# A change to a kernel

A Trainium2 kernel in raw Bass. Each change is traced through the code before it is run; then its result is given, and at the end why.

## The inputs

The reference program's inputs, by name, type and shape:

~~~text
x: float32 [8, 112, 512]
ctx_2048: float32 [8, 375, 512]
L0_attn_W_K: float32 [16, 128, 512]
L0_attn_W_Q: float32 [16, 128, 512]
L0_attn_W_V: float32 [16, 128, 512]
L0_attn_W_O: float32 [512, 2048]
L0_xattn_Wq: float32 [512, 512]
L0_xattn_Wk: float32 [512, 512]
L0_xattn_Wv: float32 [512, 512]
L0_ffn_gate_w: float32 [8, 512]
L0_ffn_expert_gate: float32 [8, 352, 512]
L0_ffn_expert_up: float32 [8, 352, 512]
L0_ffn_expert_down: float32 [8, 512, 352]
L0_ffn_shared_gate: float32 [704, 512]
L0_ffn_shared_up: float32 [704, 512]
L0_ffn_shared_down: float32 [512, 704]
~~~

## The kernel

This version passes the check below. Parts that the changes do not touch are left out, as marked.

~~~python
from contextlib import ExitStack
import concourse.bass as bass
from concourse import mybir
F32 = mybir.dt.float32
F32R = mybir.dt.float32r
U32 = mybir.dt.uint32
ALU = mybir.AluOpType
ACT = mybir.ActivationFunctionType
X = mybir.AxisListType.X
NB, T, D, NT = 8, 112, 512, 896
HT = NT // 2
KC = 4
NH, DH = 16, 128
M, MC, MS = 375, 3, 125
XH = 16
VW = 34
NE, NI = 8, 352
NS = 6
BS = 256
NBLK = (2 * NT + NE * (BS - 1)) // BS
IC = ((0, 128), (128, 128), (256, 96))
WE = KC * 2 * NI + 3 * D
class Queue:
    def __init__(self, name, sem):
        self.name, self.sem, self.n, self.ops, self.met = name, sem, 0, [], {}
    def needs(self, *tokens):
        for t in tokens:
            if t is None:
                continue
            if isinstance(t, list):
                self.needs(*t)
                continue
            key, sem, value = t
            if self.met.get(key, 0) < value:
                self.met[key] = value
                self.ops.append(("wait", sem, value))
    def __call__(self, fn, *tokens, inc=True):
        self.needs(*tokens)
        if inc:
            self.n += 1
            self.ops.append(("do", fn, self.sem))
            return (self.name, self.sem, self.n)
        self.ops.append(("do", fn, None))
        return None
    def load(self, fn, lane, *tokens):
        self.needs(*tokens)
        lane[2] += 16
        self.ops.append(("dma", fn, lane[1]))
        return (lane[0], lane[1], lane[2])
    def last(self):
        return (self.name, self.sem, self.n) if self.n else None
    def play(self, eng):
        for kind, a, b in self.ops:
            if kind == "wait":
                eng.wait_ge(a, b)
            elif kind == "dma":
                a(eng).then_inc(b, 16)
            elif b is None:
                a(eng)
            else:
                a(eng).then_inc(b, 1)
def decoder_layer(nc, x_d, ctx_d, wqk_d, wv_d, wo_d, wqx_d, wkv_d, gw_d, moe_d, wexp_d, ident_d, mask_d, cst_d,
                  out_d):
    stack = ExitStack()
    with stack:
        place = [nc.sbuf_base + 63 & ~63]
        top = nc.sbuf_usable_end & ~31
        def sb(name, shape, dt):
            n = 4
            for s in shape[1:]:
                n *= s
            t = nc.alloc_sbuf_tensor_at(name, shape, dt, offset=place[0])
            place[0] += n + 31 & ~31
            assert place[0] <= top, (name, place[0], top)
            return t
        banks = [stack.enter_context(nc.psum_tensor(f"bank{i}", [128, 512], F32)) for i in range(8)]
        def queue(name):
            return Queue(name, stack.enter_context(nc.semaphore("q_" + name)))
        pe, act, dve, pool, sp = (queue(n) for n in ("pe", "act", "dve", "pool", "sp"))
        def lane(name):
            return [name, stack.enter_context(nc.semaphore("d_" + name)), 0]
        def mm(out, w, m, start, stop, *needs, inc=False):
            return pe(lambda e: e.matmul(out, w, m, start=start, stop=stop), *needs, inc=inc)
        def mm3(out, w, m, first, last, *needs, inc=False):
            mm(out, w[0], m[0], first, False, *needs)
            mm(out, w[1], m[0], False, False)
            return mm(out, w[0], m[1], False, last, inc=inc)
        def tr(out, in_, idn, *needs, inc=False):
            return pe(lambda e: e.transpose(out, in_, idn), *needs, inc=inc)
        def copy_act(out, in_, *needs):
            return act(lambda e: e.activation(out, in_, ACT.Copy), *needs)
        def copy_dve(out, in_, *needs):
            return dve(lambda e: e.tensor_copy(out, in_), *needs)
        def tt(q, out, a, b, op, *needs):
            return q(lambda e: e.tensor_tensor(out, a, b, op), *needs)
        def split(out, src, *needs, lo=None):
            th = copy_act(out[0], src, *needs)
            return tt(lo or dve, out[1], src, out[0].bitcast(F32), ALU.subtract, th)
        def pair(name, shape):
            return sb(name + "_hi", shape, F32R), sb(name + "_lo", shape, F32R)
        def at(p, *idx):
            return p[0].__getitem__(idx), p[1].__getitem__(idx)
        ident = sb("ident", [128, 128], F32)
# ... lines 104 to 117 left out
        slots_d = nc.dram_tensor("slots", (NBLK * BS, D), F32).ap()
        y_d = nc.dram_tensor("slots_out", (NBLK * BS, D), F32).ap()
        def exp_table():
            act(lambda e: e.preload_act_table_set("natural_log_exp_and_others"), inc=False)
        exp_table()
        def rsqrt_start(y, v, t, *free):
            t = act(lambda e: e.activation(y, v, ACT.Ln), t, *free)
            return act(lambda e: e.activation(y, y, ACT.Exp, scale=-0.5), t)
        def rsqrt_end(y, v, tmp, t, *free):
            t = dve(lambda e: e.scalar_tensor_tensor(tmp, y, -0.5, y, ALU.mult, ALU.mult), t, *free)
            t = tt(dve, tmp, tmp, v, ALU.mult, t)
            return dve(lambda e: e.scalar_tensor_tensor(y, tmp, 1.5, y, ALU.add, ALU.mult), t)
# ... lines 130 to 134 left out
        def ln_stats(rows, j, R, *needs):
            t = dve(lambda e: e.bn_stats(st[0:R, j, :], rows), *needs)
            t = dve(lambda e: e.bn_aggr(mv[0:R, j, :], st[0:R, j, :]), t)
            return dve(lambda e: e.tensor_scalar(ve[0:R, j:j + 1], mv[0:R, j, 1:2], 1e-5, None, ALU.add), t)
        def ln_scale(rows, j, R, t_rstd):
            i, r = n_xn[0] % xn_use[0], n_rt[0] % 2
            n_xn[0] += 1
            n_rt[0] += 1
            t = rt_free[r] = rsqrt_end(rstd[0:R, j:j + 1], ve[0:R, j:j + 1], rt[r][0:R, 0:1], t_rstd, rt_free[r])
            return i, dve(lambda e: e.tensor_scalar(xn[i][0:R, :], rows, mv[0:R, j, 0:1], rstd[0:R, j:j + 1],
                                                    ALU.subtract, ALU.mult), t, xn_free[i])
        def ln_turn(i, t, R, bank, free, x_free, at0):
            for k in range(KC):
                tp = tr(bank[:, k * R:(k + 1) * R], xn[i][0:R, k * 128:(k + 1) * 128], ident[0:R, 0:R],
                        t, t_id, free, inc=k == KC - 1)
            xn_free[i] = tp
            to = at(xT, slice(None), slice(None), slice(at0, at0 + R))
            src = bank[:, 0:KC * R].rearrange("p (k t) -> p k t", k=KC)
            return to, src, copy_act(to[0], src, tp, x_free)
        def ln_rest(to, src, t):
            return tt(dve, to[1], src, to[0].bitcast(F32), ALU.subtract, t)
        NA = 7
# ... lines 157 to 196 left out
        PJ, SB_, TB = banks[0:6], banks[4:6], banks[6:8]
# ... lines 198 to 200 left out
        def pj_next():
            i = pj_use[n_pj[0] % len(pj_use)]
            n_pj[0] += 1
            return i
        ISQ = 1.0 / float(DH) ** 0.5
        def prep_wqk(h, free):
            i = h % 2
            t = sp.load(lambda e: e.dma_start(wqk_f[i][:, :, :], wqk_d[h]), l_wqk[i], wqk_stage[i])
            t = split(at(wqk[i], slice(None)), wqk_f[i][:, :, :], t, free, lo=pool)
            wqk_stage[i] = t
            return t
        def prep_wv(p, free):
            nonlocal wv_stage
            t = sp.load(lambda e: e.dma_start(wv_f[:, :, :], wv_d[p]), l_wv, wv_stage)
            wv_stage = split(at(wv, slice(None)), wv_f[:, :, :], t, free, lo=pool)
            return wv_stage
        def prep_wo(p, free):
            nonlocal wo_stage
            t = sp.load(lambda e: e.dma_start(wo_f[:, :, :], wo_d[p]), l_wo, wo_stage)
            wo_stage = split(at(wo, slice(None)), wo_f[:, :, :], t, free, lo=pool)
            return wo_stage
        t_wqk = [None] * NH
# ... lines 223 to 252 left out
        def project_qk(h):
            w = wqk[h % 2]
            t_done = []
            for n in range(2):
                for j in range(2):
                    i = pj_next()
                    for k in range(KC):
                        t = mm3(PJ[i][:, 0:HT], at(w, slice(None), k, slice(j * 128, j * 128 + 128)),
                                at(xT, slice(None), k, slice(n * HT, n * HT + HT)), k == 0, k == KC - 1,
                                t_wqk[h], t_xT[3 * n + 3], pj_free[i], inc=k == KC - 1)
                    f = copy_act if j else copy_dve
                    pj_free[i] = f(qk[h % 2][:, j, n * HT:n * HT + HT], PJ[i][:, 0:HT], t, t_sc[h - 2] if h >= 2 else None)
                    t_done.append(pj_free[i])
            t_pj[h] = t
# ... lines 267 to 269 left out
        def project_v(p):
            t_done = []
            for b in range(0, NB, 2):
                i = pj_next()
                for c in range(2):
                    for k in range(KC):
                        t = mm3(PJ[i][0:T, c * 256:c * 256 + 256],
                                at(xT, slice(None), k, slice((b + c) * T, (b + c + 1) * T)),
                                at(wv, slice(None), k, slice(None)), k == 0, k == KC - 1,
                                t_wvp, t_xT, pj_free[i], inc=k == KC - 1)
                f = copy_act if b % 4 else copy_dve
                pj_free[i] = f(vv[p % 2][:, b:b + 2, :], PJ[i][0:T, :].rearrange("p (c n) -> p c n", c=2), t,
# ... lines 282 to 288 left out
        def scores(h):
            q = qk[h % 2]
            for g in range(2):
                for c in range(4):
                    b = 4 * g + c
                    t = mm(SB_[g][0:T, c * T:(c + 1) * T], q[:, 0, b * T:(b + 1) * T], q[:, 1, b * T:(b + 1) * T],
                           True, True, t_qk[h], s_free[g], inc=c == 3)
                t_sc[h] = t
                t = tt(dve, sm[g][:, :, :], SB_[g][0:T, 0:4 * T].rearrange("p (c t) -> p c t", c=4),
                       mask[:, :].unsqueeze(1).to_broadcast([T, 4, T]), ALU.add, t, t_mask, t_sm[g])
                s_free[g] = t
                t = dve(lambda e, g=g: e.tensor_reduce(nm[g][:, :], sm[g][:, :, :], X, ALU.max, negate=True), t)
                t = dve(lambda e, g=g: e.tensor_scalar(nm[g][:, :], nm[g][:, :], ISQ, None, ALU.mult), t)
                for c in range(4):
# ... lines 303 to 305 left out
        def normalise(h):
            for g in range(2):
                t = dve(lambda e, g=g: e.reciprocal(rc[g][:, :], rs[g][:, :]), t_sm[g])
                t_pn[g] = tt(dve, pp[g][:, :, :], pp[g][:, :, :],
                             rc[g][:, :].unsqueeze(2).to_broadcast([T, 4, T]), ALU.mult, t)
        t_pt = [None, None]
        def transpose_p(h):
            for g in range(2):
                for c in range(4):
                    t = tr(TB[g][0:T, c * T:(c + 1) * T], pp[g][:, c, :], ident[0:T, 0:T], t_pn[g], tb_free[g],
                           inc=c == 3)
                t_pt_pe[g] = t
                f = copy_act if g else copy_dve
                tb_free[g] = t_pt[g] = f(pt[g][:, :], TB[g][0:T, 0:4 * T], t, t_av[h - 1] if h else None)
        t_wo_pe = None
        t_z = None
        def weighted_v(h):
            nonlocal t_z
            o = (h % 2) * 128
            t_done = [t_z]
            for g in range(2):
                i = pj_next()
                for c in range(4):
                    t = mm(PJ[i][:, c * T:(c + 1) * T], vv[h // 2 % 2][:, 4 * g + c, o:o + 128],
                           pt[g][:, c * T:(c + 1) * T], True, True, t_pt[g], t_v[h // 2], pj_free[i], inc=c == 3)
                pj_free[i] = split(at(zT, slice(None), h % 2, slice(g * HT, g * HT + HT)), PJ[i][:, 0:HT], t, t_wo_pe)
            t_av[h] = t
            t_z = pj_free[i]
# ... lines 334 to 337 left out
        def batch_rows(b):
            r = 0
            while r < T:
                j, p = (b * T + r) // 128, (b * T + r) % 128
                n = min(T - r, 128 - p)
                t = sp.load(lambda e, r=r, j=j, p=p, n=n: e.dma_start(xs[r:r + n, b, :], xa[p:p + n, j, :]),
                            l_r[b], t_res[j])
                r += n
            t_rows[b] = t
        def project_o(p, tiles=range(NA)):
            nonlocal t_wo_pe
            for j in tiles:
                i = pj_next()
                for c in range(2):
                    t = mm3(PJ[i][:, :], at(zT, slice(None), c, slice(j * 128, (j + 1) * 128)),
                            at(wo, slice(None), c, slice(None)), c == 0, c == 1, t_z, t_wop, pj_free[i], inc=c == 1)
                pj_free[i] = t_res[j] = tt(dve, xa[:, j, :], xa[:, j, :], PJ[i][:, :], ALU.add, t, t_res[j])
            t_wo_pe = t
        t_wkv = []
        def prep_wkv(k, stage):
            t = sp.load(lambda e: e.dma_start(wv_f[:, :, :].rearrange("p a n -> p (a n)"),
                                              wkv_d[:, k * 1024:(k + 1) * 1024]), l_wx, stage)
            t_wkv.append(split(at(wkv, slice(None), k), wv_f[:, :, :].rearrange("p (a b) n -> p a (b n)", a=2),
                               t, lo=pool))
        l_cx = [lane("cx0"), lane("cx1")]
        t_ctx = {}
# ... lines 364 to 369 left out
        def ctx_load(b, m):
            n = b * MC + m
            i = n % 2
            if b < NB:
                t_ctx[b, m] = sp.load(lambda e: e.dma_start(ctx_f[i][:, :, :], ctx_d[b, m]), l_cx[i], ctx_stage[i])
        def ctx_split(b, m):
            n = b * MC + m
            i, j = n % 2, n % 4
            if b < NB:
                ctx_stage[i] = t_ctx[b, m] = split(at(ctx[j], slice(None)), ctx_f[i][:, :, :], t_ctx[b, m], ctx_use[j],
                                                   lo=pool)
        for h in range(NH - 1):
            project_qk(h + 1)
            if h + 2 < NH:
                t_wqk[h + 2] = prep_wqk(h + 2, t_pj[h])
            if h % 2 == 0 and h + 2 < NH:
                t_wvp = prep_wv(h // 2 + 1, t_vpe)
            if h == 4:
                t_clear = sp.load(lambda e: e.dma_start(
                    slots_d.rearrange("(p r) (c d) -> p (r c) d", p=128, d=128),
                    zt[:, :].unsqueeze(1).to_broadcast([128, NBLK * BS // 32, 128])), l_z, t_zt)
            if h >= 13:
                prep_wkv(3 * h - 39, t_wkv[-1] if t_wkv else wv_stage)
# ... lines 393 to 401 left out
            if h == NH - 2:
                t_wqx = split([w[:, :, :] for w in wqx], wqx_f[:, :, :], t_wqx, t_pj[NH - 1])
                ctx_load(0, 2)
                ctx_load(1, 0)
# ... lines 406 to 416 left out
        NU = 2 * NB
# ... lines 418 to 422 left out
        def sbl(name, shape, dt, where):
            n = 4
            for s in shape[1:]:
                n *= s
            t = nc.alloc_sbuf_tensor_at(name, shape, dt, offset=room[where][0])
            room[where][0] += n + 31 & ~31
            assert room[where][0] <= room[where][1], (name, room)
            return t
        def pairl(name, shape, where):
            return sbl(name + "_hi", shape, F32R, where), sbl(name + "_lo", shape, F32R, where)
# ... lines 433 to 437 left out
        ep = [pairl(f"ep{i}", [MS, 4 * T], "xa" if i < 4 else "wo") for i in range(6)]
        ee = [sbl(f"ee{i}", [MS, 4 * T], F32, w) for i, w in enumerate(("wv", "wv", "mid"))]
        oo = [sbl(f"oo{i}", [VW, 4 * T], F32, w) for i, w in enumerate(("mid", "mask"))]
        kn = sbl("kn", [MS, 256], F32, "free")
        ss = [sbl(f"ss{i}", [MS, XH], F32, "mid") for i in range(2)]
# ... lines 443 to 447 left out
        gw = pairl("gw", [128, KC, NE], "mid")
        lT = [sbl(f"lT{i}", [NE, T], F32, w) for i, w in enumerate(("wo", "mask"))]
        lg = sbl("lg", [T, NB, NE], F32, "mask")
        t_one = None
        t_zero = []
        KB, SX, AB, TX = banks[0:2], banks[2:5], banks[5], banks[6:8]
# ... lines 454 to 456 left out
        def turn(c, n):
            i = c[0] % n
            c[0] += 1
            return i
# ... lines 461 to 466 left out
        def rows_pe(u, m):
            b, hf = u // 2, u % 2
            i, r = turn(n_kb, 2), turn(n_row, 2)
            if m == kx:
                for k in range(KC):
                    t = mm3(KB[i][0:T, 0:256], at(xT, slice(None), k, slice(b * T, (b + 1) * T)),
                            at(wqx, slice(None), k, slice(hf * 256, hf * 256 + 256)), k == 0, k == KC - 1,
                            t_xT2[b], t_wqx, kb_free[i], inc=k == KC - 1)
                t_q_pe[b] = t
                rows[u, m] = [i, r, T, t]
            else:
                j = (b * MC + m) % 4
                for k in range(KC):
                    t = mm3(KB[i][0:MS, :], at(ctx[j], slice(None), k, slice(None)),
                            at(wkv, slice(None), k, hf, slice(None)), k == 0, k == KC - 1,
                            t_ctx[b, m], t_wkv, kb_free[i], inc=k == KC - 1)
                ctx_use[j] = t
                rows[u, m] = [i, r, MS, t]
        def rows_square(u, m):
            i, r, R, t = rows[u, m]
            src, to = KB[i][0:R, 0:256], kk[r][0:R, :, 0, :].bitcast(F32)
            t_s = act(lambda e: e.activation(to, src.rearrange("p (h d) -> p h d", d=16), ACT.Square), t, kk_free[r])
            t_v = t_s
            if m != kx:
                t_v = copy_act(vb[u % 2][:, m, :, 0:16], KB[i][0:MS, 256:512].rearrange("p (h d) -> p h d", d=16), t,
                               vb_free[u % 2], t_one)
            rows[u, m] += [t_s, t_v]
        def rows_sum(u, m):
            i, r, R, t, t_s, t_v = rows[u, m]
            t = dve(lambda e: e.tensor_reduce(ss[r][0:R, :], kk[r][0:R, :, 0, :].bitcast(F32), X, ALU.add), t_s)
            rows[u, m][3] = t
            if m != kx:
                vh, vl = vb[u % 2][:, m, :, 0:16], vb[u % 2][:, m, :, 16:32]
                t_vb[u] = tt(dve, vl, KB[i][0:MS, 256:512].rearrange("p (h d) -> p h d", d=16), vh.bitcast(F32),
                             ALU.subtract, t_v, vb_free[u % 2])
        def rows_root(u, m):
            i, r, R, t = rows[u, m][0:4]
            t = act(lambda e: e.activation(rr[r][0:R, :], ss[r][0:R, :], ACT.Ln, scale=1.0 / 16, bias=epsc[0:R, 0:1]),
                    t, t_eps)
            rows[u, m][3] = act(lambda e: e.activation(rr[r][0:R, :], rr[r][0:R, :], ACT.Exp, scale=-0.5), t)
        def rows_finish(u, m, between=()):
# ... lines 508 to 524 left out
            if m == kx:
                hi, lo, first = o[:, :, 0:2, :], o[:, :, 2:4, :], o[:, :, 0, :]
            else:
                o = o.rearrange("p h (a c) d -> p h a c d", c=2)
                hi, lo, first = o[:, :, :, 0, :], o[:, :, :, 1, :], kk[r][0:R, :, 0, :]
            t = copy_dve(hi, twice, t, kk_free[r])
            first2 = first.bitcast(F32).unsqueeze(2).to_broadcast([R, XH, 2, 16])
            kn_free = rows[u, m][3] = tt(pool, lo, twice, first2, ALU.subtract, t)
        def rows_turn(u, m):
            i, r, R, t = rows[u, m][0:4]
            turned = []
            s = kk[r][0:R, :, :, :].bitcast(F32).rearrange("p (g h) a d -> p g (h a d)", h=2)
            for c in range(2):
                i = turn(n_tx, 2)
                for g in range(4):
                    tp = tr(TX[i][:, g * R:(g + 1) * R], s[:, 4 * c + g, :], ident[0:R, 0:R], t, tx_free[i], inc=g == 3)
                turned.append((i, tp))
            kk_free[r] = tp
            rows[u, m] = turned, R
        def rows_copy(u, m):
            turned, R = rows.pop((u, m))
            for c, (i, tp) in enumerate(turned):
                src = TX[i][:, 0:4 * R].rearrange("p (g t) -> p g t", g=4)
                if m == kx:
                    tx_free[i] = [q(qT[u % 2][64 * o:64 * o + 64, 4 * c:4 * c + 4, o, :], src[64 * o:64 * o + 64],
                                    tp, qT_free[u % 2], t_zero) for o, q in enumerate((copy_act, copy_dve))]
                    t_qT[u] = tx_free[i]
                else:
                    tx_free[i] = copy_act(kT[u % 2][:, 4 * c:4 * c + 4, m * MS:(m + 1) * MS], src, tp, kT_free[u % 2])
                    t_kT[u] = tx_free[i]
# ... lines 555 to 560 left out
        LO_POOL = (0, 1)
        def score_pe(u, q):
            for m in range(MC):
                i = turn(n_sx, 3)
                for c in range(2):
                    t = mm(SX[i][0:MS, c * 2 * T:(c + 1) * 2 * T], kT[u % 2][:, 2 * q + c, m * MS:(m + 1) * MS],
                           qT[u % 2][:, 2 * q + c, :, :], True, True, t_kT[u], t_qT[u], sx_free[i], inc=c == 1)
                if m == MC - 1 and q == 3:
                    kT_free[u % 2] = qT_free[u % 2] = t
                e = turn(n_ee, 3)
# ... lines 571 to 574 left out
        def score_split(u, q):
            for m in range(MC):
                e, t = probs[u, q, m]
                p = turn(n_ep, 6)
                t = copy_dve(ep[p][0][:, :], ee[e][:, :], t, ep_free[p])
                t = tt(pool if m in LO_POOL else dve, ep[p][1][:, :], ee[e][:, :], ep[p][0][:, :].bitcast(F32),
                       ALU.subtract, t, ep_free[p])
                ee_free[e] = t
                probs[u, q, m] = (p, t)
        def value_pe(u, q):
            for c in range(4):
                for m in range(MC):
# ... lines 587 to 589 left out
                    mm(o, w, ep[p][0][:, c * T:(c + 1) * T], m == 0, False, t, t_vb[u], t_one, ab_free)
                    t = mm(o, w, ep[p][1][:, c * T:(c + 1) * T], False, m == MC - 1, inc=c == 3)
                    if c == 3:
                        ep_free[p] = t
# ... lines 594 to 596 left out
        def value_copy(u, q):
            nonlocal ab_free
            i = turn(n_oo, 2)
            ab_free = copy_act(oo[i][:, :], AB[0:VW, 0:4 * T], outs[u, q], oo_free[i])
            outs[u, q] = (i, ab_free)
        t_zz = done_a
        t_row2 = t_rows
        def out_pe(u, q):
            i, t = outs.pop((u, q))
            j = turn(n_sx, 3)
            for c in range(4):
                tp = tr(SX[j][0:T, c * VW:(c + 1) * VW], oo[i][:, c * T:(c + 1) * T], ident[0:VW, 0:VW], t,
                        sx_free[j], inc=c == 3)
            oo_free[i] = tp
            outs[u, q] = (j, tp)
# ... lines 612 to 622 left out
            def multiply():
                t_mul.append(tt(dve, zz[:, :, :], zz[:, :, :], zc[:, :].unsqueeze(2).to_broadcast([T, 4, 16]),
                                ALU.mult, t0, t1))
            def add():
                nonlocal t_zz
                t_zz = t_row2[b] = tt(dve, row, row, zz[:, :, :], ALU.add, t_mul[0], t_row2[b], t_ln[b])
# ... lines 629 to 662 left out
        def gate(b, part):
            i = b % 2
            j = turn(n_tx, 2)
            if part == 5:
                for k in range(KC):
                    t = mm3(TX[j][0:NE, 0:T], at(gw, slice(None), k, slice(None)),
                            at(xT, slice(None), k, slice(b * T, (b + 1) * T)), k == 0, k == KC - 1,
                            t_xT3[b], t_gw, tx_free[j], inc=k == KC - 1)
                tx_free[j] = t_lg[b] = copy_act(lT[i][:, :], TX[j][0:NE, 0:T], t, t_lT[i])
            else:
                t = t_lT[i] = tr(TX[j][0:T, 0:NE], lT[i][:, :], ident[0:NE, 0:NE], t_lg[b], tx_free[j], inc=True)
                tx_free[j] = t_lg[b] = copy_dve(lg[:, b, :], TX[j][0:T, 0:NE], t, done_a)
        ahead = [(0, 0), (0, 1)]
        def step(new, mid, old, quad, nxt, prev, norm, first):
            def project():
                if new and new not in ahead:
                    rows_pe(*new)
            boundary = nxt and nxt[1] == 0
            if first:
                project()
            if mid:
                rows_sum(*mid)
                rows_root(*mid)
            if mid and first:
                rows_finish(*mid)
            if old:
                rows_turn(*old)
                if first or boundary:
                    rows_copy(*old)
            if norm and norm[2] == 1:
                norm[0](*norm[1:])
            if boundary and not first:
                project()
            if nxt:
                score_pe(*nxt)
            if old and not first and not boundary:
                rows_copy(*old)
            if mid and not first:
                rows_finish(*mid, between=to_add)
            else:
# ... lines 703 to 705 left out
            if nxt:
                score_split(*nxt)
            if not boundary and not first:
                project()
            if norm and norm[2] == 3:
                norm[0](*norm[1:])
                norm[0](norm[1], 4)
            if prev:
                out_pe(*prev)
                out_add(*prev)
            if norm and norm[2] in (0, 1):
                norm[0](norm[1], 2 * norm[2])
            if norm and norm[2] > 4:
                norm[0](*norm[1:])
            if quad:
# ... lines 721 to 735 left out
        for b in range(NB):
            for i, part in enumerate((0, 1, 3)):
                norms[8 * b - 1 + i] = (second_norm, b + 1, part) if b + 1 < NB else None
                norms[8 * b + 10 + i] = (third_norm, b, part)
            norms[8 * b + 13] = (gate, b, 5)
            norms[8 * b + 14] = (gate, b, 6)
        def over(name, shape, dt, offset):
            n = 4
            for d in shape[1:]:
                n *= d
            assert offset % 32 == 0 and offset + n <= top, (name, offset, n, top)
            return nc.alloc_sbuf_tensor_at(name, shape, dt, offset=offset)
        SC = KC * 256 + D
        o = top - 32768
        F = [None, over("F1", [128, WE], F32, o)]
        sf = [over(f"sf{i}", [128, SC], F32, o + i * SC * 4) for i in range(2)]
        o += WE * 4
        S0 = [over(f"S0{n}", [128, SC], F32R, o + i * SC * 4) for i, n in enumerate(("hi", "lo"))]
        S1 = [over(f"S1{n}", [128, SC], F32R, place_w + i * SC * 4) for i, n in enumerate(("hi", "lo"))]
        assert o + 2 * SC * 4 <= top and SC <= KC * D
        sg, hh, hs = [], [], []
        o = end_a
        for x_ in (sg, hh):
            x_.append(over(f"sg{o}", [128, HT], F32, o))
            o += HT * 4
        hs.append([over(f"hs0{n}", [128, HT], F32R, o + i * HT * 4) for i, n in enumerate(("hi", "lo"))])
        assert o + 2 * HT * 4 <= start_p
        hT = [over("hT0", [128, 3, BS], F32R, o)]
        o = place_w + 2 * SC * 4
        S2 = [over("S2hi", [128, SC], F32R, place_f), over("S2lo", [128, SC], F32R, o)]
        sg.append(over("sg_s", [128, HT], F32, place_f + SC * 4))
        o += SC * 4
        hh.append(over("hh_s", [128, HT], F32, o))
        hs.append([over(f"hs_s{n}", [128, HT], F32R, o + (i + 1) * HT * 4) for i, n in enumerate(("hi", "lo"))])
        end_s = o + 3 * HT * 4
        assert SC * 4 + HT * 4 <= place_w - place_f and end_s <= place_w + 2 * KC * D * 4 + 2 * XH * 64 * 4
        ring = [[S0, S1, S2], [S0]]
        l_sf = [lane("sf0"), lane("sf1")]
        sf_free, slot_free = [None, None], [None, None, None]
        t_sf, t_we = {}, {}
        def chunk_load(n, c, o=0):
            i = c % 2
            t_sf[n, c] = sp.load(lambda e: e.dma_start(sf[i][:, o:], moe_d[c, :, o:]), l_sf[i], sf_free[i])
        def chunk_split(n, c, m, o=0):
            i, j = c % 2, c % 3
            w = ring[n][j]
            t = copy_act(w[0][:, o:], sf[i][:, o:], t_sf[n, c], slot_free[j])
            sf_free[i] = t_we[n, c] = [
                tt(q, w[1][:, z], sf[i][:, z], w[0][:, z].bitcast(F32), ALU.subtract, t)
                for q, z in ((dve, slice(max(m, o), SC)), (pool, slice(o, m))) if z.start < z.stop]
        GU, AC = [banks[0], banks[1], banks[6], banks[7]], banks[2:6]
        gu_free, ac_free = [None] * 4, [None] * 4
        n_gu = [0]
        t_hs = {}
        hs_free, sg_free, hh_free = [None] * 2, [None] * 2, [None] * 2
        t_up = {}
        def up_pe(n, c, parts=(0, 1), early=False):
            w, t_w = ring[0 if early else n][c % 3], t_we[0 if early else n, c]
            for a in parts:
                g = turn(n_gu, 4)
                for k in range(KC):
                    o = k * 256 + a * 128
                    t = mm3(GU[g][:, 0:HT], at(w, slice(None), slice(o, o + 128)),
                            at(xT, slice(None), k, slice(n * HT, n * HT + HT)), k == 0, k == KC - 1,
                            t_w, t_xT3[4 * n:4 * n + 4], gu_free[g], inc=k == KC - 1)
                t_up[n, c, a] = (g, t)
        def up_act(n, c, later=False):
            (g, tg), (u, tu) = t_up.pop((n, c, 0)), t_up.pop((n, c, 1))
            j = c % 2
            s_ = sg[j][:, :]
            t = act(lambda e: e.activation(s_, GU[g][:, 0:HT], ACT.Silu), tg, sg_free[j])
            gu_free[g] = t
            t = tt(dve, hh[j][:, :], s_, GU[u][:, 0:HT], ALU.mult, t, tu, hh_free[j])
            gu_free[u] = sg_free[j] = t
            hi, lo, h_ = hs[j][0][:, :], hs[j][1][:, :], hh[j][:, :]
            t = copy_act(hi, h_, t, hs_free[j])
            def low():
                hh_free[j] = t_hs[n, c] = tt(dve, lo, h_, hi.bitcast(F32), ALU.subtract, t, hs_free[j])
            if later:
                return low
            low()
        LAST = (NS - 1, NS - 2)
        def down(n, c, tiles=range(4)):
            w = ring[n][c % 3]
            j = c % 2
            for b in tiles:
                t = mm3(AC[b][0:T, :], at(hs[j], slice(None), slice(b * T, (b + 1) * T)),
                        at(w, slice(None), slice(1024, 1536)), c == 0, c == LAST[n], t_hs[n, c], ac_free[b], inc=True)
                if c == LAST[n]:
                    t_ac[4 * n + b] = t
            hs_free[j] = slot_free[c % 3] = t
        t_ac = [None] * NB
        LEAD = 6
        def run(s):
            n = s + LEAD
            step(items[n], items[n - 1] if n else None, items[n - 2] if n > 1 else None, quads[s] if s >= 0 else None,
                 quads[s + 1] if s >= -1 else None, quads[s - 1] if s >= 1 else None, norms.get(s), s < 0)
        h = NH - 1
        rows_pe(0, 0)
        rows_pe(0, 1)
        pj_use[:] = [2, 3, 4, 5]
        pj_free[4:6] = s_free
        transpose_p(h)
        ctx_use[2:4] = [t_wqx] * 2
        ctx_split(0, 2)
        weighted_v(h)
        ctx_split(1, 0)
        tx_free[:] = tb_free
        done_e += [q.last() for q in (pe, act, dve, pool)]
        t_eps = pool(lambda e: e.memset(epsc[:, 0:1], 1e-6), done_e)
        for i in range(2):
            pool(lambda e, i=i: e.memset(vb[i][:, :, :, 32:33].bitcast(F32), 1.0), done_e)
            t_one = pool(lambda e, i=i: e.memset(vb[i][:, :, :, 33:34].bitcast(F32), 0.0), done_e)
        xn_use[0] = 1
        def last_rows(*tiles):
            project_o(h // 2, tiles)
            for b in range(NB):
                if ((b + 1) * T - 1) // 128 in tiles:
                    batch_rows(b)
        run(-6)
        last_rows(0, 1)
        run(-5)
        last_rows(2)
        t_n2[0] = ln_stats(xs[:, 0, :], 0, T, t_rows[0], t_xa)
        t_n2[0] = rsqrt_start(rstd[0:T, 0:1], ve[0:T, 0:1], t_n2[0])
        last_rows(3)
        run(-4)
        second_norm(0, 2)
        last_rows(4)
        second_norm(0, 3)
        second_norm(0, 4)
        last_rows(5)
        run(-3)
# ... lines 869 to 874 left out
        for s in range(-2, 4 * NU):
            if s == 4 * NU - 5:
                slot_free[:2] = sf_free[:] = [pe.last()] * 2
                hs_free[0] = sg_free[0] = hh_free[0] = pe.last()
                chunk_load(0, 0)
                chunk_load(0, 1)
            if s == 4 * NU - 4:
                slot_free[2] = hs_free[1] = sg_free[1] = hh_free[1] = pe.last()
            if s >= 4 * NU - 4 and s < 4 * NU - 1:
                c = s - 4 * NU + 4
                chunk_split(0, c, 1024)
                chunk_load(0, c + 2)
            run(s)
            if s == 0:
                t_gw = split(at(gw, slice(None)), gw_f[:, :, :], t_gw, done_a, lo=pool)
            if s == 4 * NU - 3:
                gu_free[0:2] = kb_free
                up_pe(0, 0, (0,))
            if s == 4 * NU - 2:
                up_pe(0, 0, (1,))
                up_act(0, 0)
                exp_table()
                gu_free[2:4] = tx_free
            if s == 4 * NU - 1:
                up_pe(0, 1, (0,))
        place[0] = base
        xg = [sb(f"xg{i}", [128, 2, D], F32) for i in range(2)]
        xgT = pair("xgT", [128, KC, BS])
        E, EW = [None, None], [None, None]
        for i in (1, 0):
            EW[i] = place[0]
            E[i] = pair(f"E{i}", [128, WE])
        F[0] = sb("F0", [128, WE], F32)
        assert EW[1] <= place_f and end_s <= EW[0]
        for k in range(2):
            ring[1].append([over(f"S{k + 3}{n}", [128, SC], F32R, EW[0] + (2 * k + i) * SC * 4)
                            for i, n in enumerate(("hi", "lo"))])
        sg1, hh1 = sb("sg1", [128, HT], F32), sb("hh1", [128, HT], F32)
        hT.append(over("hT1", [128, 3, BS], F32R, place[0]))
        hs1 = pair("hs1", [128, HT])
        yg = [sb(f"yg{i}", [128, D], F32) for i in range(4)]
        place_t = place[0]
        tab = sb("tab", [T, 2 * T + NE * NE + NBLK * NE], F32)
        small, o = {}, start_p
        for n, w in (("pr", 64), ("p2", 64), ("eq", 64), ("oh0", 64), ("oh1", 64), ("oc", 64), ("sc", 64),
                     ("le", NBLK * NE), ("cum", 72), ("mx", 8), ("m1", 8), ("m2", 8), ("f", 8), ("n", 8), ("cb", 8),
                     ("fs", 16)):
            if n in ("pr", "p2", "eq", "oh0", "mx", "m1", "m2", "f", "n", "cb"):
                small[n] = over("t_" + n, [T, w], F32, o)
                o += 4 * w
            else:
# ... lines 926 to 942 left out
        third_norm(NB - 1, 2)
        up_pe(0, 1, (1,))
        up_pe(0, 2, (0,))
        third_norm(NB - 1, 3)
        third_norm(NB - 1, 4)
        ac_free[0], ac_free[3] = sx_free[0], ab_free
        down(0, 0, (0,))
        gate(NB - 1, 5)
        gate(NB - 1, 6)
        done_b = [q.last() for q in (pe, act, dve, pool)]
        up_pe(0, 2, (1,))
        ac_free[1:3] = tx_free
        t_tab = sp.load(lambda e: e.dma_start(tab[:, 0:T], cst_d[:, 0:T]), l_tab, done_b)
        t_tab = sp.load(lambda e: e.dma_start(tab[:, 2 * T:], cst_d[:, T:]), l_tab, done_b)
        down(0, 0, (3, 1, 2))
        def m3(name):
            return small[name][:, 0:64].rearrange("p (b e) -> p b e", e=NE)
        def v(name):
            return small[name][:, 0:8]
        def each(ap):
            return ap.unsqueeze(2).to_broadcast([T, NB, NE])
        def reduce(out, in_, op, *needs):
            return dve(lambda e: e.tensor_reduce(out, in_, X, op), *needs)
        pr, p2, eq, oh, oc, sc = m3("pr"), m3("p2"), m3("eq"), [m3("oh0"), m3("oh1")], m3("oc"), m3("sc")
        o = 2 * T
        NC = -(-NT // BS)
# ... lines 969 to 986 left out
        def rows_normal(b):
            nonlocal t_rowsx
            t_rowsx = dve(lambda e: e.tensor_scalar(yb[b], xs[:, b, :], mv[0:T, b, 0:1], rstd[0:T, b:b + 1],
                                                    ALU.subtract, ALU.mult), done_b)
        def largest(src, m, k, t, between=()):
            t = t_m = reduce(m, src, ALU.max, t)
            for go in between[:1]:
                go()
            t = tt(dve, eq, src, each(m), ALU.is_equal, t)
            t = tt(dve, eq, eq, rev, ALU.mult, t, t_consts)
            for go in between[1:]:
                go()
            t = reduce(v("f"), eq, ALU.max, t)
            return t_m, tt(dve, oh[k], each(v("f")), rev, ALU.is_equal, t)
        t_m1, t0 = largest(pr, v("m1"), 0, t_p)
        low = [up_act(0, 1, later=True)]
        t = dve(lambda e: e.scalar_tensor_tensor(p2, oh[0], -2.0, pr, ALU.mult, ALU.add), t0)
        t_m2, t1 = largest(p2, v("m2"), 1, t, (low[0], lambda: low.append(up_act(0, 2, later=True))))
        chunk_split(0, 3, SC)
        chunk_load(0, 5)
        t_oc = t = tt(dve, oc, oh[0], oh[1], ALU.add, t0, t1)
# ... lines 1008 to 1014 left out
        t_cum = t
        down(0, 1)
        R = turn(n_gu, 4)
        cnt = GU[R][0:T, 64:72]
        mm(GU[R][0:T, 0:64], tab[:, 0:T], small["oc"][:, :], True, False, t_oc, t_tab, gu_free[R])
        mm(GU[R][0:T, 0:64], tab[:, T:2 * T], small["cum"][:, 0:64], False, True, t_cum, t_ones)
        t_rank = mm(cnt, tab[:, T:2 * T], small["cum"][:, 64:72], True, True, inc=True)
        down(0, 2)
        up_pe(0, 3)
        rows_normal(0)
        t = dve(lambda e: e.scalar_tensor_tensor(v("f"), v("m1"), 1e-20, v("m2"), ALU.add, ALU.add), t_m1, t_m2, t1)
# ... lines 1026 to 1044 left out
        t_cb = tt(dve, v("cb"), v("cb"), v("n"), ALU.add, t_cb, t)
        t_le = tt(dve, le, small["cb"][0:1, 0:8].unsqueeze(1).to_broadcast([1, NBLK, NE]), numbers, ALU.is_le, t_cb)
        t_le = reduce(small["p2"][0:1, 0:NBLK], le, ALU.add, t_le, t_slot)
        t_eid = dve(lambda e: e.tensor_scalar(eid[:, :], small["p2"][0:1, 0:NBLK], float(NE - 1), None, ALU.min), t_le)
        t_scatter = []
        for b in range(NB):
            if b == 4:
                chunk_split(0, 4, 0)
                up_act(0, 3)
            if b:
# ... lines 1055 to 1061 left out
        F_free = [done_b, None]
        E_free = [done_b, None]
        t_F, t_E = {}, {}
        PIECE = (0, 940, 1880, KC * 2 * NI, WE)
        def expert_load(j):
            def go(e):
                r = e.value_load(eid[0:1, j:j + 1], min_val=0, max_val=NE - 1)
                return e.dma_start(F[j % 2][:, :], wexp_d[bass.DynSlice(r, 1), :, :].rearrange("o p n -> (o p) n"))
            if j < NBLK:
                t_F[j] = sp.load(go, l_F[j % 2], t_eid, F_free[j % 2])
                t_E[j] = []
        def expert_split(j, p):
            if j >= NBLK:
                return
            i = j % 2
            z = slice(PIECE[p], PIECE[p + 1])
            t = copy_act(E[i][0][:, z], F[i][:, z], t_F[j], E_free[i])
            t_E[j].append(tt(pool if p % 2 else dve, E[i][1][:, z], F[i][:, z], E[i][0][:, z].bitcast(F32),
                             ALU.subtract, t))
            if p == 3:
                F_free[i] = list(t_E[j])
# ... lines 1083 to 1086 left out
        def rows_load(j):
            if j < NBLK:
                t_xg[j] = sp.load(lambda e: e.dma_start(
                    xg[j % 2][:, :, :], slots_d[j * BS:(j + 1) * BS, :].rearrange("(c p) d -> p c d", p=128)),
                    l_xg[j % 2], t_scatter, xg_free[j % 2])
        expert_load(0)
        up_pe(0, 4)
        chunk_split(0, 5, 0)
        down(0, 3)
        up_act(0, 4)
        expert_split(0, 0)
        expert_split(0, 1)
        up_pe(0, 5)
        down(0, 4)
        up_act(0, 5)
        expert_split(0, 2)
        expert_split(0, 3)
        up_pe(1, NS - 1, early=True)
        hx = over("hx", [128, HT], F32, place_t)
        (g, tg), (u, tu) = t_up.pop((1, NS - 1, 0)), t_up.pop((1, NS - 1, 1))
        s_ = sg[0][:, :]
        t = gu_free[g] = act(lambda e, g=g: e.activation(s_, GU[g][:, 0:HT], ACT.Silu), tg, sg_free[0])
        t_hx = gu_free[u] = sg_free[0] = tt(dve, hx[:, :], s_, GU[u][:, 0:HT], ALU.mult, t, tu, t_slot, t_eid, t_rank)
        rows_load(0)
        rows_load(1)
        F_free[1] = list(sf_free)
        expert_load(1)
        def turn_x(j, where=None):
            nonlocal t_xgT, xgT_free
            to_, free = where or (AC[2:4], [2, 3])
            fr = gu_free if where else ac_free
            if j >= NBLK:
                return
            t_h = []
            for c in range(2):
                for k in range(KC):
                    t = tr(to_[c][:, k * 128:(k + 1) * 128], xg[j % 2][:, c, k * 128:(k + 1) * 128], ident[:, :],
                           t_xg[j], fr[free[c]], inc=k == KC - 1)
                xg_free[j % 2] = t
                src = to_[c][:, :].rearrange("p (k t) -> p k t", k=KC)
                to = at(xgT, slice(None), slice(None), slice(c * 128, c * 128 + 128))
                fr[free[c]] = split(to, src, t, xgT_free)
                t_h.append(fr[free[c]])
            t_xgT = t_h
        yo_free = [t_scatter] * 4
        hT_free = [list(hs_free)]
        t_y = []
        hb_free = [list(sg_free) + list(hh_free) for _ in range(2)]
        def block(j):
            nonlocal xgT_free
            w = E[j % 2]
            t_hT = []
            expert_load(j + 2)
            for i, (o, n) in enumerate(IC):
                g = turn(n_gu, 4)
                for a in range(2):
                    for k in range(KC):
                        z = k * 2 * NI + a * NI + o
                        t = mm3(GU[g][0:n, a * BS:(a + 1) * BS], at(w, slice(None), slice(z, z + n)),
                                at(xgT, slice(None), k, slice(None)), k == 0, k == KC - 1, t_E[j][0:3], t_xgT, gu_free[g],
                                inc=k == KC - 1)
                q = i % 2
                s_, h_ = sg[q][0:n, 0:BS], hh[q][0:n, 0:BS]
                ta = act(lambda e, s_=s_, g=g, n=n: e.activation(s_, GU[g][0:n, 0:BS], ACT.Silu), t, hb_free[q])
                ta = gu_free[g] = tt(dve, h_, s_, GU[g][0:n, BS:2 * BS], ALU.mult, ta, hb_free[q])
                ta = split((hT[0][0:n, i, :], hT[1][0:n, i, :]), h_, ta, hT_free[0])
                hb_free[q] = ta
                t_hT.append(ta)
                if i < 2:
                    expert_split(j + 1, i)
                if j == NBLK - 1 and i < 2:
                    chunk_split(1, i, 1024)
            xgT_free = t
            turn_x(j + 1)
            expert_split(j + 1, 2)
            for c, parts in ((0, (0, 1)), (1, (0, 1)), (0, (2,)), (1, (2,))):
                for i in parts:
                    n = IC[i][1]
                    z = KC * 2 * NI + i * D
                    t = mm3(AC[c][:, :], (hT[0][0:n, i, c * 128:c * 128 + 128], hT[1][0:n, i, c * 128:c * 128 + 128]),
                            (w[0][0:n, z:z + D], w[1][0:n, z:z + D]), i == 0, i == 2, t_E[j], t_hT[i], ac_free[c], inc=i == 2)
                if parts[-1] < 2:
                    continue
                y = (2 * j + c) % 4
                ac_free[c] = copy_act(yg[y][:, :], AC[c][:, :], t, yo_free[y])
                yo_free[y] = sp.load(lambda e, y=y, c=c: e.dma_start(
                    y_d[j * BS + c * 128:j * BS + c * 128 + 128, :], yg[y][:, :]), l_yo[y], ac_free[c])
            expert_split(j + 1, 3)
            rows_load(j + 2)
            hT_free[0] = t
            E_free[j % 2] = t
        g = turn(n_gu, 4), turn(n_gu, 4)
        turn_x(0, ([GU[i] for i in g], g))
        down(0, 5)
        E_free[1] = list(slot_free) + list(hs_free)
        sg[1], hh[1], hs[1] = sg1, hh1, hs1
        t_xs = [None] * NB
        for b in range(4):
            ac_free[b] = t_xs[b] = tt(dve, xs[:, b, :], xs[:, b, :], AC[b][0:T, :], ALU.add, t_ac[b], t_rowsx)
        for j in range(NBLK):
            if j == NBLK - 1:
                assert j % 2 == 1
                sf_free[:] = [list(F_free[1])] * 2
                slot_free[1:3] = [E_free[0]] * 2
                chunk_load(1, 0)
                chunk_load(1, 1)
            block(j)
        t_wrote = list(yo_free)
        yb_free = list(yo_free) + [xg_free[0]] * 2 + [xg_free[1]] * 2
        hs_free[:] = [hT_free[0]] * 2
        sg_free[:], hh_free[:] = hb_free, hb_free
        back = [(b, k) for b in (4, 5, 6, 7, 0, 1, 2, 3) for k in range(2)]
        t_back = {}
        def gather(n):
            b, k = back[n]
            i = n % 8
            t_back[n] = pool.load(lambda e: e.indirect_dma_start(
                yb[i], None, y_d, bass.IndirectOffsetOnAxis(ap=slot[:, k, b:b + 1], axis=0)),
                l_yg[i], t_wrote, yb_free[i])
        t_end = []
        def add_back(n):
            b, k = back[n]
            i = n % 8
            yb_free[i] = t_xs[b] = dve(lambda e: e.scalar_tensor_tensor(
                xs[:, b, :], yb[i], w01[:, k, b:b + 1], xs[:, b, :], ALU.mult, ALU.add),
                t_back[n], t_xs[b], t_w01, t_rowsx)
            if k and b < 4:
                t_end.append(sp.load(lambda e: e.dma_start(out_d[b], xs[:, b, :]), l_out, t_xs[b]))
        up_pe(1, 0)
        chunk_load(1, 2)
        for n in range(8):
            gather(n)
        up_act(1, 0)
        chunk_split(1, 2, 0)
        for c in range(1, NS - 1):
            up_pe(1, c)
            down(1, c - 1)
            up_act(1, c)
            if c + 2 < NS:
                o = 1024 if c + 2 == NS - 1 else 0
                chunk_load(1, c + 2, o)
                chunk_split(1, c + 2, 0, o)
            for n in range(4 * (c - 1), 4 * c):
                add_back(n)
                if n + 8 < 16:
                    gather(n + 8)
        j = (NS - 1) % 2
        t_hs[1, NS - 1] = split(at(hs[j], slice(None), slice(None)), hx[:, :], t_hx, hs_free[j])
        down(1, NS - 1)
        down(1, NS - 2)
        for b in range(4, NB):
            t = tt(dve, xs[:, b, :], xs[:, b, :], AC[b - 4][0:T, :], ALU.add, t_ac[b], t_xs[b])
            t_end.append(sp.load(lambda e, b=b: e.dma_start(out_d[b], xs[:, b, :]), l_out, t))
        sp.needs(t_end[-1])
        with nc.Block() as block:
            block.sync(sp.play)
            block.gpsimd(pool.play)
            block.scalar(act.play)
            block.vector(dve.play)
            block.tensor(pe.play)
def kernel(x, ctx_2048, L0_attn_W_K, L0_attn_W_Q, L0_attn_W_V, L0_attn_W_O, L0_xattn_Wq, L0_xattn_Wk, L0_xattn_Wv,
           L0_ffn_gate_w, L0_ffn_expert_gate, L0_ffn_expert_up, L0_ffn_expert_down, L0_ffn_shared_gate,
           L0_ffn_shared_up, L0_ffn_shared_down):
    import numpy as np
    import concourse.bacc as bacc
    from concourse.bass_utils import run_bass_kernel_spmd
    def c(a):
        return np.ascontiguousarray(a)
    def inner(a):
        a = np.asarray(a)
        a = np.swapaxes(a, -1, -2)
        a = a.reshape(a.shape[:-2] + (KC, 128, a.shape[-1]))
        return np.swapaxes(a, -2, -3)
    wk, wq, wv = (np.asarray(a) for a in (L0_attn_W_K, L0_attn_W_Q, L0_attn_W_V))
    wqk = inner(np.concatenate([wq, wk], axis=1))
    wvp = inner(wv.reshape(NH // 2, 2 * DH, D))
    wo = np.asarray(L0_attn_W_O).T.reshape(NH // 2, 2, DH, D).transpose(0, 2, 1, 3)
    ctx = inner(np.asarray(ctx_2048).reshape(NB, MC, MS, D))
    wcat = np.concatenate([np.asarray(L0_xattn_Wk), np.asarray(L0_xattn_Wv)], axis=0)
    wcat = wcat.reshape(2, XH, 16, 2, D).transpose(0, 3, 1, 2, 4).reshape(2 * 512, D)
    wkv = inner(wcat).reshape(128, KC * 1024)
    wqx = inner(L0_xattn_Wq).reshape(128, KC * D)
    gw = inner(L0_ffn_gate_w)
    up = np.zeros((2, NS * 128, D), np.float32)
    up[0, :2 * NI] = np.asarray(L0_ffn_shared_gate)
    up[1, :2 * NI] = np.asarray(L0_ffn_shared_up)
    dn = np.zeros((NS * 128, D), np.float32)
    dn[:2 * NI] = np.asarray(L0_ffn_shared_down).T
    upc = inner(up.reshape(2, NS, 128, D).transpose(1, 0, 2, 3).reshape(NS, 256, D)).reshape(NS, 128, KC * 256)
    moe = np.concatenate([upc, dn.reshape(NS, 128, D)], axis=2)
    eup = inner(np.concatenate([np.asarray(L0_ffn_expert_gate), np.asarray(L0_ffn_expert_up)], axis=1))
    edn = np.zeros((NE, 3 * 128, D), np.float32)
    edn[:, :NI] = np.asarray(L0_ffn_expert_down).transpose(0, 2, 1)
    edn = edn.reshape(NE, 3, 128, D).transpose(0, 2, 1, 3).reshape(NE, 128, 3 * D)
    wexp = np.concatenate([eup.reshape(NE, 128, KC * 2 * NI), edn], axis=2)
    e = np.arange(NE)
    row = np.concatenate([(e[None, :] < e[:, None]).reshape(-1), np.repeat(np.arange(NBLK), NE)])
    cst = np.concatenate([np.triu(np.ones((T, T)), 1), np.tile(row, (T, 1))], axis=1).astype(np.float32)
    i = np.arange(T)
# ... lines 1286 to 1292 left out
    args = [nc.dram_tensor(k, a.shape, mybir.dt.from_np(a.dtype), kind="ExternalInput").ap() for k, a in arrays.items()]
    out = nc.dram_tensor("out", (NB, T, D), F32, kind="ExternalOutput").ap()
# ... lines 1295 to 1298 left out
~~~

## The check

Each version is built for the chip and then run in the instruction-level simulator with its race detector on. The run must end, and the outputs must be finite and agree with the reference within bounds. A version can fail by a data race, a semaphore race, a deadlock, NaN or inf, wrong values, a read of memory that it has not written, or a refusal by the build. The simulator fills memory that was never written with NaN and refuses most reads of bytes that still belong to an earlier tile. The race detector takes semaphore waits and drains, with what follows from them, as order. Queue order serves between TensorE's matmuls and transposes, except in the row-tile case below; on another engine it does not order a compute instruction's write after an earlier compute instruction's read, whatever the distance. It also counts as data races, when nothing orders them, two engines on one PSUM bank and 32-partition quadrant, reads included; two matmuls from different row tiles of one tiling mode into one bank and quadrant; and two Pool instructions in which different Q7 cores both read or both write the same 16 partitions, the cores being counted from each operand's start partition. A wait on an engine's compute instruction covers its earlier compute instructions. Most reads of SBUF or PSUM bytes last written under another tensor's name are refused, padding included.

## Change 1, to the kernel above

~~~diff
--- before.py
+++ after.py
@@ -815,11 +815,12 @@
                 return low
             low()
         LAST = (NS - 1, NS - 2)
-        def down(n, c, tiles=range(4)):
+        def down(n, c, tiles=range(4), h=None):
             w = ring[n][c % 3]
             j = c % 2
+            h = h or hs[j]
             for b in tiles:
-                t = mm3(AC[b][0:T, :], at(hs[j], slice(None), slice(b * T, (b + 1) * T)),
+                t = mm3(AC[b][0:T, :], at(h, slice(None), slice(b * T, (b + 1) * T)),
                         at(w, slice(None), slice(1024, 1536)), c == 0, c == LAST[n], t_hs[n, c], ac_free[b], inc=True)
                 if c == LAST[n]:
                     t_ac[4 * n + b] = t
@@ -1154,8 +1155,11 @@
                 t_hT.append(ta)
                 if i < 2:
                     expert_split(j + 1, i)
-                if j == NBLK - 1 and i < 2:
-                    chunk_split(1, i, 1024)
+                if j == NBLK - 1 and i == 0:
+                    chunk_split(1, 0, 1024)
+            if j == NBLK - 1:
+                up_pe(1, 0)
+                chunk_split(1, 1, 1024)
             xgT_free = t
             turn_x(j + 1)
             expert_split(j + 1, 2)
@@ -1212,12 +1216,13 @@
                 t_back[n], t_xs[b], t_w01, t_rowsx)
             if k and b < 4:
                 t_end.append(sp.load(lambda e: e.dma_start(out_d[b], xs[:, b, :]), l_out, t_xs[b]))
-        up_pe(1, 0)
         chunk_load(1, 2)
         for n in range(8):
             gather(n)
         up_act(1, 0)
         chunk_split(1, 2, 0)
+        hx2 = [over(f"hx{n}", [128, HT], F32R, EW[1] + i * HT * 4) for i, n in enumerate(("hi", "lo"))]
+        t_hs[1, NS - 1] = split(at(hx2, slice(None), slice(None)), hx[:, :], t_hx, E_free[1])
         for c in range(1, NS - 1):
             up_pe(1, c)
             down(1, c - 1)
@@ -1230,9 +1235,7 @@
                 add_back(n)
                 if n + 8 < 16:
                     gather(n + 8)
-        j = (NS - 1) % 2
-        t_hs[1, NS - 1] = split(at(hs[j], slice(None), slice(None)), hx[:, :], t_hx, hs_free[j])
-        down(1, NS - 1)
+        down(1, NS - 1, h=hx2)
         down(1, NS - 2)
         for b in range(4, NB):
             t = tt(dve, xs[:, b, :], xs[:, b, :], AC[b - 4][0:T, :], ALU.add, t_ac[b], t_xs[b])
~~~

### Trace

1. The diff, hunk by hunk.
- Hunk 1: `down` gains `h`, default `hs[j]`, as the stationary pair of its `mm3`; tokens and `hs_free[j] = slot_free[c % 3] = t` stay.
- Hunk 2: in the last block `chunk_split(1, 1, 1024)` moves behind the `IC` loop and `up_pe(1, 0)` goes in before it; touches `GU`, `n_gu`, `gu_free`, `xT`, S0, and the `t` given to `xgT_free`.
- Hunk 3: the old `up_pe(1, 0)` goes; new pair `hx2` at `EW[1]`, filled by a split of `hx` waiting on `t_hx`, `E_free[1]`.
- Hunk 4: the split into `hs[1]` goes; `down(1, NS - 1, h=hx2)`.

2. Numbers. NBLK = (1792 + 8·255) // 256 = 3832 // 256 = 14, so the last block is j = 13, odd, as the assert wants. WE = 4·704 + 1536 = 4352, HT = 448, SC = 1536. `hx2` takes 2·1792 = 3584 bytes from `EW[1]`, inside `E[1]` hi (17408 bytes); 1792 is a multiple of 32. No new space.

3. GU rotation in block 13. Let the counter be x; the `IC` loop takes x, x+1, x+2 mod 4, and `up_pe(1, 0)` takes x+3 and x+4 = x mod 4. In block 13 `turn_x(14)` and the `expert_split(14, ·)` calls return at once, and the down part uses `AC`, so no `turn(n_gu, 4)` lay between the two positions: the banks are those of before. Slot x waits on `gu_free[g]`, the DVE `tt` of i = 0, which waited on the Silu `ta`; slot x+3 waits on block 12's DVE `tt`. GU is banks 0, 1, 6, 7, AC banks 2 to 5. While the PE writes x+3 and x, ACT and DVE read x+1 or x+2, different banks. The results sit untouched until `up_act(1, 0)`.

4. Does `xgT_free = t` change? `up_pe` is a separate function with a local `t`, so the value is still the last `mm3` of i = 2, and no later `turn_x` uses it.

5. Operands of the moved `up_pe(1, 0)`. Weights `ring[1][0]` = S0 with token `t_we[1, 0]`, set by `chunk_split(1, 0, 1024)` at i = 0, so the key exists. It lists the DVE part (1024:1536) and the Pool part (0:1024), both behind the ACT copy of hi. S0's earlier readers: `up_pe(1, NS - 1, early=True)` reads `ring[0][2]` = S2, not S0; S0's last readers are `up_pe(0, 3)` and `down(0, 3)`, whose token is `slot_free[0]`, waited on by the split. That call did not move.

6. Is `xT` still whole at that time? Its placement is in lines left out. The read moves earlier by only the four down groups of block 13, which write `AC`, `yg`, `y_d`; it waits on `t_xT3[4:8]`. An earlier read adds no overwrite between writer and reader, and no printed instruction in block 13 writes `xT`.

7. Cycle test. PE order: i = 0, 1, 2, `up_pe(1, 0)`, downs. `up_pe` needs the ACT, DVE and Pool ops of `chunk_split(1, 0)`, which need `t_sf[1, 0]` (SP load waiting on `F_free[1]`, set in block 12) and `down(0, 3)`; all were traced earlier. `chunk_split(1, 1)` needs `t_sf[1, 1]` and `slot_free[1]` = `E_free[0]` from block 12. Every token is created before its waiter in trace order, so no cycle can form.

8. The moved `chunk_split(1, 1, 1024)` now follows the i = 2 Silu and split on ACT and DVE. It writes S3 over `E[0]` and reads `sf[1]`, apart from `sg`, `hh`, `hT`; the same explicit tokens hold. `sf_free[1]` is still set before `chunk_load(1, 3)`. `chunk_load(1, 2)` waits on `sf_free[0]` from `chunk_split(1, 0)`, unchanged.

9. `hx2` write against readers of `E[1]`. `E_free[j % 2] = t` at the end of block 13 holds the last `mm3`, i = 2, `inc=True`, a real token covering earlier PE work. The ACT copy to `hx2[0]` waits on it. The DVE subtract writing `hx2[1]` waits on `th`, so it follows transitively. The writers of `E[1]` (`expert_split(13, ·)`) were waited on by those matmuls through `t_E[j]`. The write is ordered.

10. Do other live names share those bytes? `EW[1]` = `base` + `xg` (2·4096) + `xgT` (2·4096) = base + 16384, and `assert EW[1] <= place_f and end_s <= EW[0]` puts S2, `sg_s`, `hh_s`, `hs_s` (and S1 at `place_w`) in the range of `E[1]`. In the second half `ring[1]` = S0, S3, S4, and `sg[1], hh[1], hs[1] = sg1, hh1, hs1`, so those names are dead after `down(0, 5)`. Live: `sg[0]`, `hh[0]`, `hs[0]` at `end_a`, S0 near `top`, `hx` at `place_t`, `yb`, `xT`. `E[1]` is written in full up to block 13 while `xT`, `sg[0]`, `hh[0]`, `hT[0]` are live, so they lie outside it. S3 and S4 take 4·6144 = 24576 bytes from `EW[0]`, above. The definition of `yb` is left out; the printed `yb_free` lists `yo_free` ×4 and `xg_free` ×4, the tokens of `yg` and `xg`, not of `E[1]`.

11. Read of `hx`, moved earlier. It is written under `hx` by the `tt` giving `t_hx`, all 128 × 448, and the split waits on `t_hx`; the DVE part reads it after `th`. An earlier read only shortens the span in which it must survive.

12. Read of `hx2`. `down(1, 5)` reads columns b·112 to (b+1)·112, b = 0..3, up to 448, all written under `hxhi` and `hxlo`, waiting on `t_hs[1, 5]`, the DVE token that follows the ACT copy. Operand types match those of `split` and `mm3` on `hs`: F32R SBUF pairs, an F32 source. `h or hs[j]` tests a Python list.

13. Waits removed with the old split. It waited on `hs_free[1]` only to protect its own write to `hs[1]`. The loop runs c = 1..4: `up_act(1, 4)` writes `hs[0]` after `hs_free[0]` = `down(1, 2)`; `down(1, 3)` reads `hs[1]`; nothing writes `hs[1]` later. `down(1, 5)` uses slot 5 % 3 = 2, S4. Does it wait for chunk 5's weights? It needs `t_hs` and `ac_free` only. Before, `t_hs[1, 5]` came from ops queued after `chunk_split(1, 5, 0, 1024)`; now it comes from ops traced before the loop, so that cover is gone and needs a replacement.

14. Chunk 5 is split at c = 3, after `up_act(1, 3)`, with m = 0, o = 1024: ACT writes S4 hi, DVE writes lo over 1024:1536; the Pool slice (1024, 0) is empty. At c = 4 `up_pe(1, 4)` waits on `t_we[1, 4]` and `gu_free` from c = 2; `down(1, 3)` waits on `t_hs[1, 3]`, the DVE op of `up_act(1, 3)`, traced before the chunk 5 split. Then `up_act(1, 4)` gives `t_hs[1, 4]`, which would cover it, but only `down(1, NS - 2)` waits on it, and that comes after `down(1, NS - 1)`. `ac_free` was last set in block 13 and the b loop before it. `t_we[1, 5]` is never waited on: no `up_pe(1, 5)` runs in the second half, the early one using `t_we[0, 5]`.

15. So the PE can go from `down(1, 3)` straight into `down(1, 5)`, reading `S4[:, 1024:1536]` with no wait reaching the ACT copy or DVE subtract of chunk 5. That split also waits on a DMA, `chunk_load(1, 5, 1024)`. The bytes already carry the S4 name from chunk 2, so a stale read is not refused as foreign.

16. Weighing. Banks, space and `hx2` close. The read of chunk 5's down weights by `down(1, NS - 1, h=hx2)` is unordered against its ACT and DVE writes on every schedule; wrong values are only possible, depending on timing. The forecast is a data race on S4.

Verdict before the run: it fails with a data race (chance of passing: 4 in 100).

### Result

The version failed with a data race.

~~~text
RaceCondition: Single-core race (core 0)
READ(S4hi_182) without proper synchronization with prior op WRITE(S4hi_182) which is Activation instruction #1218, but this READ is only synchronized with Activation instructions through #1217.
Prior Instruction I-3919 : ACT Activation wait:S[q_pe]>=1158 out=[dt.float32r@S4hi_182_set+1024:[[1536, 128], [1, 512]]] in=[dt.float32@sf1_155_set+1024:[[1536, 128], [1, 512]], 0, 1, 0] func=ActivationFunctionType.Copy  update:S[q_act]++1
Current Instruction I-16241 :  PE Matmult out=[dt.float32@bank2_set:[[512, 112], [1, 512]]] in=[dt.float32r@S4hi_182_set+1024:[[1536, 128], [1, 512]], dt.float32r@hxhi_211_set:[[448, 128], [1, 112]]] start_tensor_calc=False stop_tensor_calc=False tile_size=(128, 128) tile_position=(0, 0) 
~~~

## Trying a fix

Steps 13 to 15 found this: ACT #1218 writes `S4hi` from column 1024 out of `sf1`, the chunk 5 copy, while the PE read with `hxhi` is `down(1, NS - 1, h=hx2)`, covered only through #1217. `down` must wait for `t_we[n, c]` itself, its weights' token.

~~~diff
--- before.py
+++ after.py
@@ -822,5 +822,6 @@
             for b in tiles:
                 t = mm3(AC[b][0:T, :], at(h, slice(None), slice(b * T, (b + 1) * T)),
-                        at(w, slice(None), slice(1024, 1536)), c == 0, c == LAST[n], t_hs[n, c], ac_free[b], inc=True)
+                        at(w, slice(None), slice(1024, 1536)), c == 0, c == LAST[n], t_hs[n, c], t_we[n, c], ac_free[b],
+                        inc=True)
                 if c == LAST[n]:
                     t_ac[4 * n + b] = t
~~~

`t_we[1, 5]` is the DVE subtract into `S4lo`, which waits for ACT #1218, so both halves precede the read. Every other `down` has its key, and its `up_pe` already waited on that list, so no other wait is added. The chunk 5 split needs only `down(1, 2)` and its load, both earlier, so no cycle forms. The remaining risk is a fault behind the first, in left-out placements around `hx2`; it looks small. Chance of passing: 93 in 100.

The patched version passed the check.

The run confirms the forecast: with `t_we[n, c]` among the waits of `down` the version passes, though it was not run on a chip. The patch cures the fault. Only `down(1, NS - 1, h=hx2)` gains a wait, and it needs one; the early split of `hx` and the moved `up_pe(1, 0)` both stay. The run tests the hunks together, so it proves none alone. The printed lines show no other place to mend.

## Why change 1 failed

The rule comes from the check: across engines only semaphore waits and drains, and what follows from them, give order. In the passing kernel the late split of `hx` followed chunk 5's split on ACT and DVE, so its token covered both writes.

A chip is exposed too: the Trainium skill, "Trainium Architecture — The Big Picture", says engines synchronize only through semaphores, so the matmul could read chunk 2's down weights or a half-written slot.

The trace in hindsight. The forecast of the trace was right, and its reasoning held where it decided the case, in steps 13 and 15. One detail of step 14 is false: `ac_free[2]` and `ac_free[3]` were last set by `turn_x(13)` in block 12, not by the b loop, and `ac_free[0]` and `ac_free[1]` in block 13; all four precede the chunk 5 split, so the conclusion stands. Steps 6 and 10 rested on left-out lines, the placement of `xT` and the definition of `yb`; the patched version keeps the moved `up_pe(1, 0)` and `hx2` at `EW[1]`, and the check raises nothing on either. The DVE write of the S4 lo half, named in step 15, is not in the message; the same token closes it.

To carry over. When a producer is moved earlier in trace order, list every operand of its consumer and find the wait that orders each: the producer's token may have been the only cover for writes queued ahead of it on the same engines.
